# A change to a kernel

A Trainium2 kernel in raw Bass. Each change is traced through the code before it is run; then its result is given, and at the end why.

## The inputs

From the reference program:

~~~python
kernel_name = 'mk_flamingo_gated_d1_seqx_r2_639a69'
~~~

The reference program's inputs, by name, type and shape:

~~~text
x: float32 [2, 1024, 2048]
ctx_4096: float32 [2, 2048, 2048]
g_xattn: float32 [1]
g_ffn: float32 [1]
L0_xattn_x1_scale: float32 [1]
L0_xattn_x1_zp: float32 [1]
L0_xattn_x2_scale: float32 [1]
L0_xattn_x2_zp: float32 [1]
L0_ffn_weight: float32 [2048, 2048]
~~~

## The kernel

This version passes the check below.

~~~python
import concourse.bass as bass
from concourse import mybir
from contextlib import ExitStack
def flamingo_gated_block(nc, x, ctx, g_xattn, g_ffn, s1, z1, s2, z2, weight, out):
    f32, bf16 = mybir.dt.float32, mybir.dt.bfloat16
    i8, i16, i32 = mybir.dt.int8, mybir.dt.int16, mybir.dt.int32
    ALU, ACT, AX = mybir.AluOpType, mybir.ActivationFunctionType, mybir.AxisListType
    P = 128
    B, S, D = x.shape
    M = S // P
    K = D // P
    NC = 512
    C = D // NC
    U = C * M
    KP = 2
    PIECES = K // KP
    PW = KP * NC
    NB = 4
    WT = D // P
    TP = 3
    HELD = WT // 2
    TPC = NC // P
    EPS, FLOOR, QP = 1e-5, 1e-5, 127.0
    assert K == WT and M == 2 * NB and K * P == D and ctx.shape == (B, D, D)
    def unit(b, ffn, c, m):
        return (2 * b + ffn) * U + (c // 2) * 2 * M + (m // NB) * 2 * NB + (c % 2) * NB + m % NB
    UPPER = C * PIECES
    AGAIN = UPPER + 2 * HELD
    LATER = AGAIN + 2 * HELD
    def ctx_item(piece):
        return piece if piece < UPPER else LATER + piece - UPPER
    def turn_ln1(b, m):
        return m if b == 0 else 4 * M + m
    def turn_ln2(b, m):
        return (M + m if m < NB else 2 * M + m) if b == 0 else 5 * M + m
    def turn_w(t):
        return M + NB + t if t < HELD else 2 * M + t
    def times(n):
        return sum(1 for i in range(n % TP, n + 1, TP) if not turn_w(HELD) <= i <= turn_w(WT - 1))
    def turned(n):
        return 16 * (n // 2 + 1)
    def again_item(t, half):
        return AGAIN + 2 * (t - HELD) + half
    LN1_OPS, LN2_OPS, PEAK_OPS = 8, 7, 5
    x_t = x.rearrange("b (m p) d -> (b m) p d", p=P)
    out_t = out.rearrange("b (m p) d -> (b m) p d", p=P)
    ctx_t = ctx.rearrange("b (g p i) n -> b g p i n", p=P, i=KP)
    w_t = weight.rearrange("(t p) i -> t p i", p=P)
    es = ExitStack()
    with es:
        def sb(name, shape, dt):
            return es.enter_context(nc.sbuf_tensor(name, shape, dt))
        def sem(name):
            return es.enter_context(nc.semaphore(name))
        h = sb("h", [P, M, D], f32)
        lhs = sb("lhs", [P, M, K, P], bf16)
        q2 = sb("q2", [P, 2, K, NC], bf16)
        tw = sb("tw", [P, C, K, NC], bf16)
        w_held = tw[:, :, :, :].rearrange("p c k n -> p (c k n)").bitcast(f32)
        ring = sb("ring", [P, NB, PW], f32)
        ctx_i8 = sb("ctx_i8", [P, NB, PW], i8)
        tile_i8 = sb("tile_i8", [P, TP, D], i8)
        turned_i8 = sb("turned_i8", [P, 2, D // 2], i16)
        smalls = sb("smalls", [P, 360], f32)
        taken = [0]
        def small(*shape):
            n = shape[0] * (shape[1] if len(shape) > 1 else 1)
            taken[0] += n
            ap = smalls[:, taken[0] - n:taken[0]]
            return ap.rearrange("p (a n) -> p a n", n=shape[1]) if len(shape) > 1 else ap
        raw = small(6)
        th = small(2)
        dz = small(2)
        inv_s = small(2)
        two_inv = small(1)
        gain1 = small(1)
        gate2 = small(1)
        minus_dz = small(2)
        rest = small(2, 2)
        parts = small(3).bitcast(bf16).rearrange("p (i z) -> p i z", z=2)
        odd = small(2)
        odd_sum = small(1)
        odd_zero = small(1).bitcast(i32)
        stats = small(M, 6 * C)
        a1, b1 = small(M), small(M)
        a2, b2 = small(M), small(M)
        half_amax = small(M)
        gain2 = small(M)
        mv, ve, sd, rs, tsd = ([small(2 if i == 0 else 1) for _ in range(2)] for i in range(5))
        hr1 = small(1)
        hr2, nb2 = small(M), small(M)
        amax = small(1)
        inv_amax = small(1)
        w_part = small(2 * HELD + HELD)
        w_sum = small(1)
        w_all = small(1)
        w_mean = small(1)
        w_scale = small(1)
        gate_w = small(1)
        acc = [es.enter_context(nc.psum_tensor(f"acc{i}", [P, NC], f32)) for i in range(NB)]
        spare = es.enter_context(nc.psum_tensor("spare", [P, D], f32))
        gates_in = sem("gates_in")
        quant_in = sem("quant_in")
        x0_in = [sem(f"x0_in{c}") for c in range(C)]
        x_in = [sem(f"x_in{j}") for j in range(NB)]
        ring_in = [sem(f"ring_in{j}") for j in range(NB)]
        held_in = [sem(f"held_in{t}") for t in range(HELD)]
        ring_used = [sem(f"ring_used{j}") for j in range(NB)]
        consts = sem("consts")
        zero_parts = sem("zero_parts")
        tanh_done = sem("tanh_done")
        ctx_ready = sem("ctx_ready")
        ln1 = sem("ln1")
        ln2 = sem("ln2")
        sqrt1 = sem("sqrt1")
        sqrt2 = sem("sqrt2")
        peak = sem("peak")
        half_ln = sem("half_ln")
        i8_ready = [sem(f"i8_ready{j}") for j in range(TP)]
        turn_done = [sem(f"turn_done{j}") for j in range(2)]
        lhs_x = sem("lhs_x")
        lhs_h = sem("lhs_h")
        tw_ready = sem("tw_ready")
        held_abs = sem("held_abs")
        w_steps = sem("w_steps")
        w_all_done = sem("w_all_done")
        acc_done = sem("acc_done")
        acc_free = sem("acc_free")
        gain2_done = sem("gain2_done")
        stored = [sem(f"stored{j}") for j in range(NB)]
        block = es.enter_context(nc.Block())
        def flat(ap):
            return ap.rearrange("p a n -> p (a n)")
        def converted(n):
            for b in range(B):
                for m in range(M):
                    if n == turn_ln1(b, m):
                        return lhs_x, b * M + m + 1
                    if n == turn_ln2(b, m):
                        return lhs_h, b * M + m + 1
            return tw_ready, next(t for t in range(WT) if n == turn_w(t)) + 1
        def pairs_apart(n):
            return turned_i8[:, n % 2, :].bitcast(i8).rearrange("p (g q i) -> p g i q", q=P, i=2)
        def landed(eng, i):
            eng.wait_ge(ring_in[i % NB], 16 * (i // NB + 1))
        @block.sync
        def _(sp):
            loads = []
            def pace(landing, value, size):
                behind = 0
                for earlier, reached, its_size in reversed(loads):
                    if behind >= 2:
                        sp.wait_ge(earlier, reached)
                        break
                    behind += its_size
                loads.append((landing, value, size))
            def load_x(b, m):
                pace(x_in[m % NB], 32 * (2 * b + m // NB + (m % NB > 0)), 2)
                if m > NB:
                    sp.wait_ge(x_in[m % NB], 32 * (2 * b + 1))
                for cols in (slice(0, PW), slice(PW, D)):
                    sp.dma_start(h[:, m, cols], x_t[b * M + m][:, cols]).then_inc(x_in[m % NB], 16)
            def load_item(i, src):
                pace(ring_in[i % NB], 16 * (i // NB + 1), 1)
                if i >= NB:
                    sp.wait_ge(ring_used[i % NB], i // NB)
                place = ring[:, i % NB, :]
                sp.dma_start(place if len(src.shape) == 2 else place.rearrange("p (k n) -> p k n", k=KP),
                             src).then_inc(ring_in[i % NB], 16)
            def load_ctx(piece):
                b, c, p = piece // (C * PIECES), piece // PIECES % C, piece % PIECES
                load_item(ctx_item(piece), ctx_t[b, p, :, :, c * NC:(c + 1) * NC])
            def load_upper(first, n):
                load_item(first + n, w_t[HELD + n // 2][:, n % 2 * PW:(n % 2 + 1) * PW])
            def load_held(t):
                pace(held_in[t], 32, 2)
                for s in range(0, D, PW):
                    sp.dma_start(w_held[:, t * D + s:t * D + s + PW], w_t[t][:, s:s + PW]).then_inc(held_in[t], 16)
            def store(b, pair, m):
                cols = slice(pair * 2 * NC, (pair + 1) * 2 * NC)
                sp.wait_ge(acc_free, NB + 1 + unit(b, 1, 2 * pair + 1, m))
                sp.dma_start(out_t[b * M + m][:, cols], h[:, m, cols]).then_inc(stored[m % NB], 16)
            for c in range(C):
                sp.dma_start(h[:, 0, c * NC:(c + 1) * NC], x_t[0][:, c * NC:(c + 1) * NC]).then_inc(x0_in[c], 16)
            for n, v in enumerate((g_xattn, g_ffn)):
                sp.dma_start(raw[:, n:n + 1], v.rearrange("(a n) -> a n", a=1).to_broadcast([P, 1])).then_inc(gates_in, 16)
            def load_pieces(first, end):
                for piece in range(first, end):
                    load_ctx(piece)
            load_pieces(0, 2)
            load_x(0, 1)
            load_pieces(2, 4)
            load_x(0, 2)
            load_pieces(4, 7)
            load_x(0, 3)
            load_pieces(7, 12)
            load_x(0, 4)
            load_pieces(12, 16)
            for m in range(NB + 1, M):
                load_x(0, m)
            load_pieces(16, 20)
            for t in (0, 1, 2):
                load_held(t)
            load_pieces(20, 24)
            for t in (3, 4):
                load_held(t)
            load_pieces(24, 28)
            for t in (5, 6):
                load_held(t)
            load_pieces(28, 32)
            load_held(7)
            for n in range(2 * HELD):
                load_upper(UPPER, n)
            for n in range(NB):
                load_upper(AGAIN, n)
            for j in range(NB):
                load_upper(AGAIN, NB + j)
                store(0, 0, j)
            for j in range(NB):
                load_upper(AGAIN, 2 * NB + 2 * j)
                load_upper(AGAIN, 2 * NB + 2 * j + 1)
                store(0, 0, NB + j)
            for p in range(2 * PIECES):
                load_ctx(UPPER + p)
            for half in range(2):
                for j in range(NB + 1):
                    m = half * NB + j
                    if j < NB:
                        store(0, 1, m)
                    if j:
                        sp.wait_ge(stored[j - 1], 16 * (3 + half))
                        load_x(1, m - 1)
            for p in range(2 * PIECES, 4 * PIECES):
                load_ctx(UPPER + p)
            with sp.Fori(0, 2) as pair:
                with sp.Fori(0, 2) as half:
                    for j in range(NB):
                        sp.wait_ge(acc_free, pair * (2 * M) + half * (2 * NB) + (NB + 1 + unit(1, 1, 1, j)))
                        cols = bass.ds(pair * (2 * NC), 2 * NC)
                        sp.dma_start(out_t[bass.ds(half * NB + (M + j), 1), :, cols].rearrange("o p d -> p (o d)"),
                                     flat(h[:, bass.ds(half * NB + j, 1), cols])).then_inc(stored[j], 16)
            for j in range(NB):
                sp.wait_ge(stored[j], 16 * B * 4)
        @block.gpsimd
        def _(pool):
            def quant(n, tile, scale, offset):
                if n >= TP:
                    pool.wait_ge(turn_done[(n - TP) % 2], turned(n - TP))
                nc.gpsimd.tensor_scalar(tile_i8[:, n % TP, :], tile, scale, offset,
                                        ALU.mult, ALU.add).then_inc(i8_ready[n % TP], 1)
            def quant1(b, m):
                pool.wait_ge(ln1, (b * M + m + 1) * LN1_OPS)
                quant(turn_ln1(b, m), h[:, m, :], a1[:, m:m + 1], b1[:, m:m + 1])
            def quant2(b, m):
                pool.wait_ge(peak, (b * M + m + 1) * PEAK_OPS)
                quant(turn_ln2(b, m), h[:, m, :], a2[:, m:m + 1], b2[:, m:m + 1])
            def ctx_quant(piece):
                i = ctx_item(piece)
                landed(pool, i)
                pool.wait_ge(ctx_ready, piece - (NB - 1))
                nc.gpsimd.tensor_scalar(ctx_i8[:, piece % NB, :], ring[:, i % NB, :], inv_s[:, 1:2], dz[:, 1:2],
                                        ALU.mult, ALU.add).then_inc(ring_used[i % NB], 1)
            def held_quant(t):
                quant(turn_w(t), w_held[:, t * D:(t + 1) * D], w_scale[:, 0:1], 0.0)
            def again_quant(t):
                n = turn_w(t)
                pool.wait_ge(turn_done[(n - TP) % 2], turned(n - TP))
                for half in range(2):
                    i = again_item(t, half)
                    landed(pool, i)
                    nc.gpsimd.tensor_scalar(tile_i8[:, n % TP, half * PW:(half + 1) * PW], ring[:, i % NB, :],
                                            w_scale[:, 0:1], 0.0, ALU.mult, ALU.add).then_inc(ring_used[i % NB], 1)
            def step(count, ins):
                count[0] += 1
                ins.then_inc(zero_parts, 1)
                pool.wait_ge(zero_parts, count[0])
            pool.wait_ge(consts, 1)
            G, n = nc.gpsimd, [0]
            step(n, G.tensor_scalar(minus_dz[:, :], dz[:, :], -1.0, 0.0, ALU.mult, ALU.add))
            step(n, G.tensor_copy(parts[:, 0, :], minus_dz[:, :]))
            step(n, G.tensor_tensor(rest[:, 0, :], minus_dz[:, :], parts[:, 0, :], ALU.subtract))
            step(n, G.tensor_copy(parts[:, 1, :], rest[:, 0, :]))
            step(n, G.tensor_tensor(rest[:, 1, :], rest[:, 0, :], parts[:, 1, :], ALU.subtract))
            step(n, G.tensor_copy(parts[:, 2, :], rest[:, 1, :]))
            step(n, G.tensor_tensor(odd[:, :], dz[:, :], dz[:, :], ALU.mult))
            step(n, G.tensor_tensor(odd_sum[:, :], odd[:, 0:1], odd[:, 1:2], ALU.add))
            step(n, G.tensor_scalar(odd_zero[:, :], odd_sum[:, :], 0.0, None, ALU.is_gt))
            for m in range(NB):
                quant1(0, m)
            for piece in range(PIECES, 2 * PIECES):
                ctx_quant(piece)
            for m in range(NB, M):
                quant1(0, m)
            for piece in range(2 * PIECES, 4 * PIECES):
                ctx_quant(piece)
            for m in range(NB - 1):
                quant2(0, m)
            pool.wait_ge(w_steps, 1)
            nc.gpsimd.partition_all_reduce(w_all[:, :], w_sum[:, :], P, bass.bass_isa.ReduceOp.add).then_inc(w_all_done, 1)
            quant2(0, NB - 1)
            pool.wait_ge(w_steps, 3)
            for t in range(1, HELD, 2):
                held_quant(t)
            for m in range(NB, M):
                quant2(0, m)
            for t in range(HELD + 1, WT, 2):
                again_quant(t)
            for piece in range(4 * PIECES, 6 * PIECES):
                ctx_quant(piece)
            for m in range(M):
                quant1(1, m)
            for piece in range(6 * PIECES, 8 * PIECES):
                ctx_quant(piece)
            for m in range(M):
                quant2(1, m)
        @block.scalar
        def _(act):
            for n, v in enumerate((z1, z2, s1, s2)):
                act.dma_start(raw[:, 2 + n:3 + n], v.rearrange("(a n) -> a n", a=1).to_broadcast([P, 1])).then_inc(quant_in, 16)
            act.wait_ge(gates_in, 2 * 16)
            nc.scalar.activation(th[:, :], raw[:, 0:2], ACT.Tanh).then_inc(tanh_done, 1)
            def ctx_quant(piece):
                i = ctx_item(piece)
                landed(act, i)
                if piece >= NB:
                    act.wait_ge(ctx_ready, piece - (NB - 1))
                nc.scalar.activation(ctx_i8[:, piece % NB, :], ring[:, i % NB, :], ACT.Identity,
                                     bias=dz[:, 1:2], scale=inv_s[:, 1:2]).then_inc(ring_used[i % NB], 1)
            def ctx_bf(piece):
                i, chunk, p = ctx_item(piece), piece // PIECES, piece % PIECES
                act.wait_ge(ring_used[i % NB], i // NB + 1)
                if chunk >= 2:
                    act.wait_ge(acc_done, unit((chunk - 2) // C, 0, (chunk - 2) % C, M - 1) + 1)
                nc.scalar.activation(flat(q2[:, chunk % 2, p * KP:(p + 1) * KP, :]), ctx_i8[:, piece % NB, :],
                                     ACT.Copy).then_inc(ctx_ready, 1)
            def ctx_pieces(first, end):
                ctx_quant(first)
                for piece in range(first, end):
                    if piece + 1 < end:
                        ctx_quant(piece + 1)
                    ctx_bf(piece)
            def ctx_chunk(chunk):
                for p in range(PIECES):
                    ctx_bf(chunk * PIECES + p)
            def deviation1(b, m):
                act.wait_ge(ln1, (b * M + m) * LN1_OPS + 3)
                nc.scalar.activation(sd[0][:, :], ve[0][:, :], ACT.Sqrt).then_inc(sqrt1, 1)
            def deviation2(b, m):
                act.wait_ge(ln2, (b * M + m) * LN2_OPS + 3)
                nc.scalar.activation(sd[1][:, :], ve[1][:, :], ACT.Sqrt).then_inc(sqrt2, 1)
            def halve(b, m):
                t = b * M + m
                act.wait_ge(ln2, (t + 1) * LN2_OPS)
                if t:
                    act.wait_ge(peak, (t - 1) * PEAK_OPS + 1)
                else:
                    act.wait_ge(held_abs, HELD)
                nc.scalar.activation(spare[:, :], h[:, m, :], ACT.Identity,
                                     bias=nb2[:, m:m + 1], scale=hr2[:, m:m + 1]).then_inc(half_ln, 1)
            def turn(n):
                if n >= 2:
                    act.wait_ge(*converted(n - 2))
                act.dma_start_transpose(turned_i8[:, n % 2, :].rearrange("p (g q) -> p g q", q=P),
                                        tile_i8[:, n % TP, :].bitcast(i16)).then_inc(turn_done[n % 2], 16)
            def turn_whole(n):
                act.wait_ge(i8_ready[n % TP], times(n))
                turn(n)
            def turn1(b, m):
                turn_whole(turn_ln1(b, m))
            def turn2(b, m):
                turn_whole(turn_ln2(b, m))
            def ln_h_bf(b, m):
                n = turn_ln2(b, m)
                act.wait_ge(turn_done[n % 2], turned(n))
                act.wait_ge(acc_done, unit(b, 0, C - 1, m) + 1)
                nc.scalar.activation(lhs[:, m, :, :].rearrange("p (g i) q -> p g i q", i=2), pairs_apart(n),
                                     ACT.Copy).then_inc(lhs_h, 1)
            def turn_weight(t):
                if t < HELD:
                    turn_whole(turn_w(t))
                else:
                    for half in range(2):
                        i = again_item(t, half)
                        act.wait_ge(ring_used[i % NB], i // NB + 1)
                    turn(turn_w(t))
            def upper_sum(*halves):
                for n in halves:
                    i = UPPER + n
                    landed(act, i)
                    place = ring[:, i % NB, :]
                    nc.scalar.activation(place, place, ACT.Abs, accum_out=w_part[:, n:n + 1]).then_inc(ring_used[i % NB], 1)
            def held_sum(t):
                act.wait_ge(held_in[t], 32)
                if t:
                    act.wait_ge(held_abs, t)
                nc.scalar.activation(spare[:, :], w_held[:, t * D:(t + 1) * D], ACT.Abs,
                                     accum_out=w_part[:, 2 * HELD + t:2 * HELD + t + 1]).then_inc(held_abs, 1)
            def held_quant(t):
                n = turn_w(t)
                act.wait_ge(turn_done[(n - TP) % 2], turned(n - TP))
                act.wait_ge(w_steps, 3)
                nc.scalar.activation(tile_i8[:, n % TP, :], w_held[:, t * D:(t + 1) * D], ACT.Identity,
                                     scale=w_scale[:, 0:1]).then_inc(i8_ready[n % TP], 1)
            def again_quant(t):
                n = turn_w(t)
                act.wait_ge(turn_done[(n - TP) % 2], turned(n - TP))
                for half in range(2):
                    i = again_item(t, half)
                    landed(act, i)
                    nc.scalar.activation(tile_i8[:, n % TP, half * PW:(half + 1) * PW], ring[:, i % NB, :], ACT.Identity,
                                         scale=w_scale[:, 0:1]).then_inc(ring_used[i % NB], 1)
            deviation1(0, 0)
            ctx_pieces(0, 2)
            turn1(0, 0)
            deviation1(0, 1)
            ctx_pieces(2, 4)
            turn1(0, 1)
            deviation1(0, 2)
            ctx_pieces(4, 7)
            turn1(0, 2)
            deviation1(0, 3)
            ctx_pieces(7, 8)
            turn1(0, 3)
            for piece in range(8, 14):
                ctx_bf(piece)
            deviation1(0, 4)
            for piece in range(14, 16):
                ctx_bf(piece)
            for m in range(NB + 1, M):
                deviation1(0, m)
                turn1(0, m - 1)
            turn1(0, M - 1)
            for t in (0, 1, 2):
                held_sum(t)
            ctx_chunk(2)
            for t in (3, 4):
                held_sum(t)
            ctx_chunk(3)
            for t in (5, 6, 7):
                held_sum(t)
            for m in range(NB):
                upper_sum(4 * m)
                deviation2(0, m)
                upper_sum(4 * m + 1)
                upper_sum(4 * m + 2)
                halve(0, m)
                if m >= 1:
                    turn2(0, m - 1)
                upper_sum(4 * m + 3)
                if m >= 2:
                    ln_h_bf(0, m - 2)
            held_quant(0)
            turn2(0, 3)
            ln_h_bf(0, 2)
            turn_weight(0)
            deviation2(0, 4)
            ln_h_bf(0, 3)
            halve(0, 4)
            turn_weight(1)
            held_quant(2)
            deviation2(0, 5)
            turn_weight(2)
            turn_weight(3)
            halve(0, 5)
            held_quant(4)
            deviation2(0, 6)
            turn_weight(4)
            turn_weight(5)
            halve(0, 6)
            held_quant(6)
            deviation2(0, 7)
            turn_weight(6)
            turn_weight(7)
            halve(0, 7)
            turn2(0, 4)
            turn2(0, 5)
            ln_h_bf(0, 4)
            turn2(0, 6)
            ln_h_bf(0, 5)
            again_quant(8)
            turn2(0, 7)
            ln_h_bf(0, 6)
            turn_weight(8)
            ln_h_bf(0, 7)
            turn_weight(9)
            for t in range(HELD + 2, WT, 2):
                again_quant(t)
                turn_weight(t)
                turn_weight(t + 1)
            ctx_chunk(4)
            ctx_chunk(5)
            for m in range(M):
                deviation1(1, m)
                if m % NB:
                    turn1(1, m - 1)
                if m % NB == NB - 1:
                    turn1(1, m)
            ctx_chunk(6)
            ctx_chunk(7)
            for half in range(2):
                for j in range(NB):
                    m = half * NB + j
                    deviation2(1, m)
                    halve(1, m)
                    if j >= 1:
                        turn2(1, m - 1)
                    if j >= 2:
                        ln_h_bf(1, m - 2)
                turn2(1, m)
                ln_h_bf(1, m - 1)
                ln_h_bf(1, m)
        @block.tensor
        def _(pe):
            pe.wait_ge(zero_parts, 9)
            other_zero = pe.value_load(odd_zero[0:1, 0:1], min_val=0, max_val=1)
            def zero_point_terms(bank, m, cc):
                with pe.Fori(0, K) as k:
                    mk = lhs[:, bass.ds(m, 1), bass.ds(k, 1), :].rearrange("p a b n -> p (a b n)")
                    ck = q2[:, bass.ds(cc, 1), bass.ds(k, 1), :].rearrange("p a b n -> p (a b n)")
                    ones = [[parts[:, i, z:z + 1] for i in range(3)] for z in range(2)]
                    for i in range(3):
                        nc.tensor.matmul(bank, ones[0][i].to_broadcast([P, P]), ck, start=False, stop=False)
                        nc.tensor.matmul(bank, mk, ones[1][i].to_broadcast([P, NC]), start=False, stop=False)
                        for o in range(3):
                            nc.tensor.matmul(bank, ones[0][i].to_broadcast([P, P]), ones[1][o].to_broadcast([P, NC]),
                                             start=False, stop=False)
            for b in range(B):
                with pe.Fori(0, 2) as pair, pe.Fori(0, 2) as half, pe.Fori(0, 2) as cc:
                    for j in range(NB):
                        m = half * NB + j
                        pe.wait_ge(lhs_x, half * NB + (b * M + j + 1))
                        pe.wait_ge(acc_free, pair * (2 * M) + half * (2 * NB) + cc * NB + (unit(b, 0, 0, j) + 1))
                        for k in range(K):
                            if j == 0 and k % KP == 0:
                                pe.wait_ge(ctx_ready, pair * (2 * PIECES) + cc * PIECES + (b * C * PIECES + k // KP + 1))
                            if k == K - 1:
                                with pe.If(other_zero != 0):
                                    zero_point_terms(acc[j][:, :], m, cc)
                            done = nc.tensor.matmul(acc[j][:, :], flat(lhs[:, bass.ds(m, 1), k, :]), flat(q2[:, bass.ds(cc, 1), k, :]),
                                                    start=(k == 0), stop=(k == K - 1))
                        done.then_inc(acc_done, 1)
                with pe.Fori(0, 2) as pair, pe.Fori(0, 2) as half, pe.Fori(0, 2) as cc:
                    for j in range(NB):
                        m = half * NB + j
                        if b == 0 and j == 0:
                            pe.wait_ge(tw_ready, pair * (2 * TPC) + cc * TPC + TPC)
                        pe.wait_ge(lhs_h, half * NB + (b * M + j + 1))
                        pe.wait_ge(acc_free, pair * (2 * M) + half * (2 * NB) + cc * NB + (unit(b, 1, 0, j) + 1))
                        for k in range(K):
                            done = nc.tensor.matmul(acc[j][:, :], flat(lhs[:, bass.ds(m, 1), k, :]),
                                                    flat(tw[:, bass.ds(pair * 2 + cc, 1), k, :]),
                                                    start=(k == 0), stop=(k == K - 1))
                        done.then_inc(acc_done, 1)
        @block.vector
        def _(dve):
            V = nc.vector
            def step(count, s, ins):
                count[0] += 1
                ins.then_inc(s, 1)
                dve.wait_ge(s, count[0])
            V.memset(gate_w[:, :], 0.0).then_inc(acc_free, NB)
            dve.wait_ge(quant_in, 4 * 16)
            n_const = [0]
            step(n_const, consts, V.tensor_scalar(dz[:, :], raw[:, 2:4], -128.0, None, ALU.add))
            step(n_const, consts, V.reciprocal(inv_s[:, :], raw[:, 4:6]))
            step(n_const, consts, V.tensor_scalar(two_inv[:, :], inv_s[:, 0:1], 2.0, None, ALU.mult))
            def gains():
                dve.wait_ge(tanh_done, 1)
                n = n_const
                step(n, consts, V.tensor_scalar(gain1[:, :], th[:, 0:1], raw[:, 4:5], raw[:, 5:6], ALU.mult, ALU.mult))
                step(n, consts, V.tensor_scalar(gate2[:, :], th[:, 1:2], 2.0 / QP, None, ALU.mult))
            def half_rstd(n, s, i, out, done, count):
                dve.wait_ge(done, count)
                step(n, s, V.reciprocal(rs[i][:, :], sd[i][:, :]))
                step(n, s, V.scalar_tensor_tensor(out=tsd[i][:, :], in0=rs[i][:, :], scalar=ve[i][:, 0:1],
                                                  in1=sd[i][:, :], op0=ALU.mult, op1=ALU.add))
                step(n, s, V.reciprocal(out, tsd[i][:, :]))
            def ln_x_var(b, m):
                if b or m:
                    dve.wait_ge(x_in[m % NB], 32 * (2 * b + m // NB + (1 if m % NB else 0)))
                n = [(b * M + m) * LN1_OPS]
                for c in range(C):
                    if b == m == 0:
                        dve.wait_ge(x0_in[c], 16)
                    last = V.bn_stats(stats[:, m, 6 * c:6 * c + 6], h[:, m, c * NC:(c + 1) * NC])
                step(n, ln1, last)
                step(n, ln1, V.bn_aggr(mv[0][:, :], stats[:, m, :]))
                step(n, ln1, V.tensor_scalar(ve[0][:, :], mv[0][:, 1:2], EPS, None, ALU.add))
            def ln_x_scale(b, m):
                n = [(b * M + m) * LN1_OPS + 3]
                half_rstd(n, ln1, 0, hr1[:, :], sqrt1, b * M + m + 1)
                step(n, ln1, V.tensor_scalar(a1[:, m:m + 1], hr1[:, :], two_inv[:, 0:1], None, ALU.mult))
                step(n, ln1, V.scalar_tensor_tensor(out=b1[:, m:m + 1], in0=mv[0][:, 0:1], scalar=a1[:, m:m + 1], in1=dz[:, 0:1],
                                                    op0=ALU.mult, op1=ALU.subtract, reverse1=True))
            def ln_h_var(b, m):
                n = [(b * M + m) * LN2_OPS + 1]
                dve.wait_ge(ln2, n[0])
                step(n, ln2, V.bn_aggr(mv[1][:, :], stats[:, m, :]))
                step(n, ln2, V.tensor_scalar(ve[1][:, :], mv[1][:, 1:2], EPS, None, ALU.add))
            def ln_h_scale(b, m):
                n = [(b * M + m) * LN2_OPS + 3]
                half_rstd(n, ln2, 1, hr2[:, m:m + 1], sqrt2, b * M + m + 1)
                step(n, ln2, V.tensor_scalar(nb2[:, m:m + 1], mv[1][:, 0:1], hr2[:, m:m + 1], -1.0, ALU.mult, ALU.mult))
            def ln_h_peak(b, m):
                t = b * M + m
                n = [t * PEAK_OPS]
                dve.wait_ge(half_ln, t + 1)
                step(n, peak, V.tensor_reduce(amax[:, :], spare[:, :], AX.X, ALU.max, apply_absolute_value=True))
                step(n, peak, V.tensor_scalar(half_amax[:, m:m + 1], amax[:, :], FLOOR / 2, None, ALU.max))
                step(n, peak, V.reciprocal(inv_amax[:, :], half_amax[:, m:m + 1]))
                step(n, peak, V.tensor_scalar(a2[:, m:m + 1], hr2[:, m:m + 1], inv_amax[:, 0:1], QP, ALU.mult, ALU.mult))
                step(n, peak, V.tensor_scalar(b2[:, m:m + 1], nb2[:, m:m + 1], inv_amax[:, 0:1], QP, ALU.mult, ALU.mult))
            def ln_x_bf(b, m):
                n = turn_ln1(b, m)
                dve.wait_ge(turn_done[n % 2], turned(n))
                V.tensor_copy(lhs[:, m, :, :].rearrange("p (g i) q -> p g i q", i=2), pairs_apart(n)).then_inc(lhs_x, 1)
            def weight_bf(t):
                c = t // TPC
                if t % TPC == 0:
                    for n in (turn_w(2 * c), turn_w(2 * c + 1)):
                        dve.wait_ge(i8_ready[n % TP], times(n))
                n = turn_w(t)
                dve.wait_ge(turn_done[n % 2], turned(n))
                V.tensor_scalar(tw[:, c, :, t % TPC * P:(t % TPC + 1) * P].rearrange("p (g i) q -> p g i q", i=2),
                                pairs_apart(n), 1.0, -1.0, ALU.min, ALU.max).then_inc(tw_ready, 1)
            def add_xattn(b, c, m):
                u = unit(b, 0, c, m)
                hc = h[:, m, c * NC:(c + 1) * NC]
                dve.wait_ge(acc_done, u + 1)
                V.scalar_tensor_tensor(out=hc, in0=acc[m % NB][:, :], scalar=gain1[:, 0:1], in1=hc,
                                       op0=ALU.mult, op1=ALU.add).then_inc(acc_free, 1)
                dve.wait_ge(acc_free, u + NB + 1)
                last = V.bn_stats(stats[:, m, 6 * c:6 * c + 6], hc)
                if c == C - 1:
                    last.then_inc(ln2, 1)
            def add_ffn(b, c, m, u=None):
                if u is None:
                    u, hc, gain = unit(b, 1, c, m), h[:, m, c * NC:(c + 1) * NC], gain2[:, m:m + 1]
                    bank = acc[m % NB]
                    if c == 0:
                        V.tensor_scalar(gain, half_amax[:, m:m + 1], gate_w[:, 0:1], None, ALU.mult).then_inc(gain2_done, 1)
                        dve.wait_ge(gain2_done, b * M + m + 1)
                dve.wait_ge(acc_done, u + 1)
                V.scalar_tensor_tensor(out=hc, in0=bank[:, :], scalar=gain, in1=hc,
                                       op0=ALU.mult, op1=ALU.add).then_inc(acc_free, 1)
            def weight_scale():
                dve.wait_ge(held_abs, HELD)
                for j in range(NB):
                    dve.wait_ge(ring_used[j], AGAIN // NB)
                n = [0]
                step(n, w_steps, V.tensor_reduce(w_sum[:, :], w_part[:, :], AX.X, ALU.add))
                dve.wait_ge(w_all_done, 1)
                step(n, w_steps, V.tensor_scalar(w_mean[:, :], w_all[:, :], 1.0 / (D * D), EPS, ALU.mult, ALU.max))
                step(n, w_steps, V.reciprocal(w_scale[:, :], w_mean[:, :]))
                step(n, w_steps, V.tensor_scalar(gate_w[:, :], w_mean[:, :], gate2[:, 0:1], None, ALU.mult))
            A, Z = range(NB), range(NB, M)
            def second_pair(b):
                for half in (A, Z):
                    for m in half:
                        add_xattn(b, 2, m)
                        if m == NB:
                            ln_h_peak(b, m - 1)
                            if b == 0:
                                weight_scale()
                    for m in half:
                        add_xattn(b, 3, m)
                        ln_h_var(b, m)
                        if m % NB:
                            ln_h_peak(b, m - 1)
                        ln_h_scale(b, m)
                        if b == 0 and m >= NB:
                            weight_bf(2 * (m - NB))
                            weight_bf(2 * (m - NB) + 1)
                ln_h_peak(b, M - 1)
            def ln_x(b, m):
                ln_x_var(b, m)
                ln_x_scale(b, m)
            for m in A:
                ln_x(0, m)
                if m == 0:
                    gains()
                else:
                    ln_x_bf(0, m - 1)
            add_xattn(0, 0, 0)
            ln_x_bf(0, NB - 1)
            ln_x(0, 4)
            add_xattn(0, 0, 1)
            add_xattn(0, 0, 2)
            ln_x(0, 5)
            add_xattn(0, 0, 3)
            ln_x_bf(0, 4)
            ln_x(0, 6)
            add_xattn(0, 1, 0)
            ln_x_bf(0, 5)
            ln_x(0, 7)
            add_xattn(0, 1, 1)
            ln_x_bf(0, 6)
            add_xattn(0, 1, 2)
            ln_x_bf(0, 7)
            add_xattn(0, 1, 3)
            for c in (0, 1):
                for m in Z:
                    add_xattn(0, c, m)
            second_pair(0)
            for m in A:
                add_ffn(0, 0, m)
            for m in A:
                add_ffn(0, 1, m)
            for c in (0, 1):
                for m in Z:
                    add_ffn(0, c, m)
                    weight_bf(HELD + NB * c + m - NB)
            for c in (2, 3):
                for m in A:
                    add_ffn(0, c, m)
            for m in Z:
                add_ffn(0, 2, m)
                ln_x(1, m - NB)
                if m > NB:
                    ln_x_bf(1, m - NB - 1)
            for m in Z:
                add_ffn(0, 3, m)
                if m == NB:
                    ln_x_bf(1, NB - 1)
            for m in A:
                add_xattn(1, 0, m)
                ln_x(1, NB + m)
                if m:
                    ln_x_bf(1, NB + m - 1)
            for m in A:
                add_xattn(1, 1, m)
                if m == 0:
                    ln_x_bf(1, M - 1)
            for c in (0, 1):
                for m in Z:
                    add_xattn(1, c, m)
            second_pair(1)
            for half in (A, Z):
                for c in (0, 1):
                    for m in half:
                        add_ffn(1, c, m)
            for half in (A, Z):
                for c in (2, 3):
                    for m in half:
                        add_ffn(1, c, m)
_INS = ["x", "ctx_4096", "g_xattn", "g_ffn", "L0_xattn_x1_scale", "L0_xattn_x1_zp", "L0_xattn_x2_scale",
        "L0_xattn_x2_zp", "L0_ffn_weight"]
def kernel(**inputs):
    import numpy as np
    import concourse.bacc as bacc
    from concourse.bass_utils import run_bass_kernel_spmd
    nc = bacc.Bacc("TRN2", target_bir_lowering=False, num_devices=1, dynamic_dma_scratch_size=64)
    arrays, args = {}, []
    for name in _INS:
        a = np.ascontiguousarray(inputs[name])
        arrays[f"in_{name}"] = a
        args.append(nc.dram_tensor(f"in_{name}", a.shape, mybir.dt.from_np(a.dtype), kind="ExternalInput").ap())
    shape = np.asarray(inputs["x"]).shape
    out = nc.dram_tensor("out", shape, mybir.dt.float32, kind="ExternalOutput").ap()
    flamingo_gated_block(nc, args[0], args[1], args[2], args[3], args[4], args[5], args[6], args[7], args[8], out)
    return run_bass_kernel_spmd(nc, [arrays], core_ids=[0]).results[0]["out"]
~~~

## The check

Each version is built for the chip and then run in the instruction-level simulator with its race detector on. The run must end, and the outputs must be finite and agree with the reference within bounds. A version can fail by a data race, a semaphore race, a deadlock, NaN or inf, wrong values, a read of memory that it has not written, or a refusal by the build. The simulator fills memory that was never written with NaN and refuses most reads of bytes that still belong to an earlier tile.

## Change 1, to the kernel above

~~~diff
--- before.py
+++ after.py
@@ -659,9 +659,9 @@
                     for m in half:
                         add_xattn(b, 2, m)
                         if m == NB:
-                            ln_h_peak(b, m - 1)
                             if b == 0:
                                 weight_scale()
+                            ln_h_peak(b, m - 1)
                     for m in half:
                         add_xattn(b, 3, m)
                         ln_h_var(b, m)
@@ -706,10 +706,12 @@
                 add_ffn(0, 0, m)
             for m in A:
                 add_ffn(0, 1, m)
-            for c in (0, 1):
-                for m in Z:
-                    add_ffn(0, c, m)
-                    weight_bf(HELD + NB * c + m - NB)
+                weight_bf(HELD + m)
+            for m in Z:
+                add_ffn(0, 0, m)
+                weight_bf(HELD + m)
+            for m in Z:
+                add_ffn(0, 1, m)
             for c in (2, 3):
                 for m in A:
                     add_ffn(0, c, m)
~~~

### Trace

1. The diff, in order.
   - Hunk 1, `second_pair`: at m = NB, `weight_scale()` (b = 0 only) now precedes `ln_h_peak(b, m - 1)`. Touches `w_steps`, `w_all_done`, `peak`, `half_ln`, `spare`, `gate_w`.
   - Hunk 2a: `weight_bf(HELD + m)` joins the A loop of `add_ffn(0, 1, m)`, so t = 8..11. Touches `tw[:, 2]`, `turn_done`, `tw_ready`.
   - Hunk 2b: Z loop of `add_ffn(0, 0, m)` with `weight_bf(HELD + m)`, so t = 12..15, on `tw[:, 3]`.
   - Hunk 2c: a separate Z loop of `add_ffn(0, 1, m)` with no weight work. Touches `acc`, `h`, `acc_free`.

2. Constants: D = 2048, M = 8, K = 16, C = 4, U = 32, PIECES = 8, UPPER = 32, HELD = 8, AGAIN = 48. Turn numbers for t ≥ 8 are 16 + t, so 24..31.

3. Hunk 1: can `weight_scale` wait on something that now follows it? It waits for `ring_used[j]` ≥ 12, which ends with `upper_sum(15)` on scalar. Before that, scalar runs `halve(0, 3)`, needing `ln2` 28 and `peak` 11, and `turn2(0, 2)`, needing `quant2(0, 2)` and so `peak` 15. Peaks 0, 1 and 2 were issued in the A loop (m = 1, 2, 3), and `ln_h_scale(0, 3)` gives `ln2` 28. The wait `w_all_done` needs gpsimd past `quant2(0, 0..2)` only; `quant2(0, NB - 1)`, which needs `peak` 20, stands after the all-reduce. No cycle.

4. Hunk 1, `spare`: could `halve(0, 4)` overwrite it before the delayed peak reads it? It waits `peak` ≥ (4 - 1)·5 + 1 = 16, which is the completion of the delayed reduce. Closed there.

5. Hunk 2, coverage and aliasing. The old t was 8 + 4c + m - 4, giving 8..15; the new set is the same, in the same order. `tw[:, 2]` covers 16 KiB per partition, holding `w_held` tiles 4 and 5; `tw[:, 3]` holds tiles 6 and 7. `weight_bf` at t = 8 and 12 still waits on `i8_ready` for `turn_w(2 * c)` and `turn_w(2 * c + 1)`, and the turns of tiles 0..7 were already consumed in `second_pair(0)`. The overwrite is ordered.

6. Hunk 2a: do weights 8..11 reach the ring in time? Items are 48 + 2(t - 8) + half. SP loads 48..51 (t = 8, 9) ahead of any store. Then `load_upper(AGAIN, NB + j)` followed by `store(0, 0, j)`: item 52 is free of stores, 53 follows store 0, 54 store 1, 55 store 2. Store j waits `acc_free` ≥ 5 + unit(0, 1, 1, j) = 5 + 36 + j = 41 + j.
   After `add_ffn(0, 1, 0)` the count is 4 + 32 + 4 + 1 = 41, so store 0 goes. `weight_bf(10)` stands behind `add_ffn(0, 1, 2)`, count 43; item 53 needed 41. `weight_bf(11)` stands behind count 44; item 55 needed 43. These four complete.

7. Hunk 2b, first trip: m = 4, `add_ffn(0, 0, 4)` raises `acc_free` to 45, then `weight_bf(12)` needs items 56 and 57. SP's second loop at j = 0 issues `load_upper(AGAIN, 2 * NB)` and the next, after store(0, 0, 3) at 44. They load, are quantized and turned; `weight_bf(12)` completes.

8. Hunk 2b, second trip: m = 5, `add_ffn(0, 0, 5)` raises `acc_free` to 46, then `weight_bf(13)` runs `dve.wait_ge(turn_done[n % 2], turned(n))` with n = 29. That turn needs gpsimd's `again_quant(13)`, which waits `landed(pool, i)` for items 58 and 59. On SP these are the j = 1 loads, behind `store(0, 0, NB + j)` for j = 0, that is store(0, 0, 4).

9. What does store(0, 0, 4) require? unit(0, 1, 1, 4) = 32 + 0 + 8 + 4 + 0 = 44, so `sp.wait_ge(acc_free, ...)` asks 5 + 44 = 49. Vector stands at 46. The missing increments are `add_ffn(0, 0, 6)`, `add_ffn(0, 0, 7)` and `add_ffn(0, 1, 4)`, all behind `weight_bf(13)` in vector's own program. Every `acc_free` increment comes from vector. Could turn 29's count be met by another transfer? `turned(29)` = 16·15 = 240 on `turn_done[1]`, which is exactly the fifteenth odd turn; later turns follow it on scalar. No.

10. Consistency with the earlier order: there `weight_bf(12)` followed `add_ffn(0, 1, 4)`, count 4 + 32 + 8 + 4 + 1 = 49, and `weight_bf(13)` came after 50. Store(0, 0, 4) was released before t = 13 was needed, so the count agrees.

11. Hunk 2c: moving `add_ffn(0, 1, m)` last leaves the bank order c = 0 then c = 1, matching `unit`; no new conflict, and it is never reached.

12. Weighing: hunk 1 closes. Hunk 2b makes a cycle on every schedule: vector waits for turn 29, which waits for items 58 and 59, which wait behind SP's store, which waits for vector's `acc_free` 49. The forecast is a hang, with no earlier fault found.

Verdict before the run: it deadlocks (chance of passing: 2 in 100).

### Result

The version deadlocked.

~~~text
DeadlockException: Deadlock detected!
simulate(): machine quiescent with 9 timeline(s) still parked — deadlock:
  Core 0: PL waits for SP, SP waits for DVE, DVE waits for ACT, ACT waits for PL.
  The program has branches, so an instruction said to be still to come may never run.
  Core 0: PL is stuck at I-729 (TensorScalarPtr, kernel.py:271): ring_in2 (Sem112) is 224 and must be >= 240. SP I-285 (DMACopy, kernel.py:168) would add 16, but comes 2 instructions after I-282, where SP is stuck; 9 more instructions would add to it.
  Core 0: SP is stuck at I-282 (DMACopy, kernel.py:182): acc_free (Sem148) is 46 and must be >= 49. DVE I-4932 (TensorScalarPtr, kernel.py:644) would add 1, but comes 3 instructions after I-4928, where DVE is stuck; 85 more instructions would add to it.
  Core 0: DVE is stuck at I-4928 (TensorScalarPtr, kernel.py:624): turn_done1 (Sem140) is 224 and must be >= 240. ACT I-1244 (DmaTransposeAnt, kernel.py:363) would add 16, but comes 1 instruction after I-1243, where ACT is stuck; 9 more instructions would add to it.
  Core 0: ACT is stuck at I-1243 (EventSemaphore, just before kernel.py:363): ring_used2 (Sem124) is 14 and must be >= 15. PL I-729 (TensorScalarPtr, kernel.py:271) would add 1, but PL is stuck at it; 9 more instructions would add to it.
  Core 0: PE is stuck at I-5710 (FusedRegOps, just before k
~~~

## Trying a fix

Steps 8 and 9 found it: DVE, at `acc_free` 46, waits for `turn_done1` 240 while SP needs 49. Hence PL lacks `ring_in2` 240, ACT `ring_used2` 15. Converting beside `add_ffn(0, 1, m)` supplies 49 first and leaves SP's order alone. The message is cut at PE.

~~~diff
--- before.py
+++ after.py
@@ -710,7 +710,7 @@
             for m in Z:
                 add_ffn(0, 0, m)
-                weight_bf(HELD + m)
             for m in Z:
                 add_ffn(0, 1, m)
+                weight_bf(HELD + m)
             for c in (2, 3):
                 for m in A:
~~~

Stores of tiles 4, 5 and 6 need `acc_free` 49, 50 and 51; `weight_bf(13)`, `weight_bf(14)` and `weight_bf(15)` now stand behind 50, 51 and 52. Weights 8 to 11 keep the earlier place the change gave them, and `tw_ready` still reaches 12 and 16 before pair 1 needs them. What remains is a race hidden behind the hang, in the early overwrite of `tw[:, 2]` or the moved `weight_scale()`; their existing waits appear to cover both. Chance of passing: 93 in 100.

The patched version passed the check.

The run confirms that converting weights 12 to 15 beside `add_ffn(0, 1, m)` removes the hang and shows no race behind it; the patched version was not run on a chip. The patch cures the fault. It gives up hunk 2b, since those four weights stand again where the kernel had them. The other place to mend is sync's second store loop. Hunk 1 and hunk 2a passed together, and neither was tested alone.

## Why change 1 failed

The rule, from the code and the message: sync runs in program order, so a store's wait holds back every later load. Before the change, vector reached each of these weights only after the add that released the store in front of its loads: `weight_bf(12)` came behind count 49 and `weight_bf(13)` behind 50.

The semaphore waits are part of the program, and the Trainium skill's page "Debugging Trainium Hangs" lists unsatisfiable waits as a cause, so a chip would hang as well (not run).

The trace in hindsight. Steps 8 and 9 decided it, and they hold: the counts they derive are the ones the message prints. Recounted: store j of the first four waits for 41 + j, items 53 and 55 for 41 and 43, and the old order had 49 at `weight_bf(12)` and 50 at `weight_bf(13)`. The run reaching the Z loop confirms steps 3, 6 and 7, which found no earlier stall. The patched version keeps hunk 1 and the early place of weights 8 to 11 and passes, which agrees with steps 3 to 6. No step rested on a left-out line.

To carry over. When weight work is moved ahead of adds whose count releases stores, list the loads that work needs, find the stores in front of them on the loading queue, and compare each store's wait with the count reached at the new place, past the first trip as well.
